# A change to a kernel

A Trainium2 kernel in raw Bass. Each change is traced through the code before it is run; then its result is given, and at the end why.

## The inputs

The reference program's inputs, by name, type and shape:

~~~text
x: float32 [8, 1024, 1024]
ctx_512: float32 [8, 64, 256]
L0_xattn_Wq: float32 [1024, 1024]
L0_xattn_Wkv_expand: float32 [2048, 256]
L0_xattn_Wout: float32 [1024, 1024]
L0_ffn_weight: bfloat16 [1024, 1024]
~~~

## The kernel

This version passes the check below. Parts that the changes do not touch are left out, as marked.

~~~python
from contextlib import ExitStack
import concourse.bass as bass
from concourse import mybir
F32 = mybir.dt.float32
F16 = mybir.dt.float16
BF16 = mybir.dt.bfloat16
U32 = mybir.dt.uint32
ALU = mybir.AluOpType
ACT = mybir.ActivationFunctionType
AX = mybir.AxisListType
ROWS_MAX = bass.bass_isa.ReduceOp.max
P = 128
HD = 64
LN_EPS = 1e-5
E4M3_MAX = 448.0
AMAX_TO = 2.0 ** 13
M_SCALE = 2.0 ** -20
N_SCALE = 2.0 ** -14
XN_SCALE = 2.0 ** 10
# ... lines 20 to 25 stand in the diff
MASKED = -3.0e38
def xattn_ffn_kernel(nc, x, ctx, Wq, Wkv, Wout, Wffn, out):
    B, S, H = x.shape
    SK, L = ctx.shape[1:]
    NH = H // HD
    NP = NH // 2
    CT = H // P
    LT = L // P
    TB = S // P
    T = B * TB
    KEYS = B * SK
    HALF = 512
# ... lines 38 to 40 left out
    with ExitStack() as scope:
        def sb(name, shape, dt):
            return scope.enter_context(nc.sbuf_tensor(name, shape, dt))
        def sem(name):
            return scope.enter_context(nc.semaphore(name))
        x1_dram = nc.dram_tensor("x1_scratch", [T * P, H], F32, kind="Internal").ap()
        kv_dram = nc.dram_tensor("kv_scratch", [2, P, 2 * NP, KEYS], F16, kind="Internal").ap()
        wq_stack = sb("wq_stack", [P, NH, H], F16)
        wo_t = sb("wo_t", [P, 2, NP, H], F16)
        m_buf = sb("m_buf", [P, 2, CT, H], F16)
        n_buf = sb("n_buf", [P, 2, NP, H], F16)
# ... lines 52 to 54 left out
        w8_raw = sb("w8_raw", [P, CT, H], BF16)
        tile_space = sb("tile_space", [P, 13, H], F32)
        xa = [tile_space[:, i, :] for i in (0, 1)]
        xr = [tile_space[:, i, :] for i in (2, 3)]
        xn = xa
        x1 = [tile_space[:, i, :] for i in (6, 7)]
        dev = xr
        sub = tile_space[:, 9, :]
# ... lines 63 to 69 left out
        xt_buf = [halves(i) for i in (5, 8)]
        pt_buf = [halves(i) for i in (10, 11)]
        xt_blocks = [blocks(i) for i in (5, 8)]
        pt_blocks = [blocks(i) for i in (10, 11)]
        ident = sb("ident", [P, P], F32)
        ident_bf = sb("ident_bf", [P, P], BF16)
# ... lines 76 to 81 left out
        from_f16 = sb("from_f16", [P, 4], F32)
        score_scale = sb("score_scale", [P, 1], F32)
        out_scale = sb("out_scale", [P, 1], F32)
        small = sb("small", [P, 16], F32)
        stats_a = sb("stats_a", [P, 2, 6], F32)
        stats_b = sb("stats_b", [P, 2, 6], F32)
        mv_a = [sb(f"mv_a{i}", [P, 2], F32) for i in (0, 1)]
        mv_b = sb("mv_b", [P, 2], F32)
        veps = [sb(f"veps_x{i}", [P, 1], F32) for i in (0, 1)]
# ... lines 91 to 96 stand in the diff
        mean1 = sb("mean1", [P, T], F32)
# ... lines 98 to 105 stand in the diff
        ps_x = scope.enter_context(nc.psum_tensor("ps_x", [P, H], F32))
        ps_p = scope.enter_context(nc.psum_tensor("ps_p", [P, H], F32))
        def flat(t):
            return t[:].rearrange("p a b c -> p (a b c)")
        wq_f = flat(m_buf).bitcast(F32).rearrange("p (j c) -> p j c", c=H)
        wout_f = flat(n_buf).bitcast(F32).rearrange("p (a c) -> p a c", c=H)
        wkv_f = tile_space[:, 8:12, :].rearrange("p a (b l) -> p (a b) l", l=L)
        ctx_f = tile_space[:, 12, :].rearrange("p (a l) -> p a l", l=L)
        wkv_t = tile_space[:, 4:8, :].rearrange("p (a q) r -> p a (q r)", a=LT)
# ... lines 115 to 154 left out
        got_xr = [sem("got_xr0"), sem("got_xr1")]
# ... lines 156 to 162 left out
        p_lo = sem("p_lo")
# ... lines 164 to 166 left out
        grow_free = [sem("grow_free0"), sem("grow_free1")]
        s_full = sem("s_full")
# ... lines 169 to 171 left out
        o_full = sem("o_full")
        x1_ready = sem("x1_ready")
        a_stats = sem("a_stats")
        a_aggr = sem("a_aggr")
        b_stats = sem("b_stats")
        b_aggr = sem("b_aggr")
# ... lines 178 to 181 left out
        kept = sem("kept")
        mean_ready = sem("mean_ready")
        dev_ready = sem("dev_ready")
        x1_done = sem("x1_done")
        x1_stored = [sem("x1_stored0"), sem("x1_stored1")]
# ... lines 187 to 198 stand in the diff
        quant_ready = sem("quant_ready")
        g_done = sem("g_done")
        a_done = sem("a_done")
        got_x1 = [sem(f"got_x1_{i}") for i in range(8)]
# ... lines 203 to 205 left out
        r_ready = sem("r_ready")
        r_full = sem("r_full")
        rt_ready = sem("rt_ready")
        y_full = sem("y_full")
# ... lines 210 to 218 stand in the diff
        x2 = [tile_space[:, i, :] for i in range(X2)]
        flat_n = flat(n_buf)
        v_t, u_t, g_t, a_t = ([flat_n[:, i * 2048:(i + 1) * 2048].bitcast(F32) for i in (k, k + 1)] for k in (0, 2, 4, 6))
        r_t = [tile_space[:, 10, :].bitcast(BF16)[:, i * H:(i + 1) * H] for i in (0, 1)]
        rt_t = [tile_space[:, 11, :].bitcast(BF16)[:, i * H:(i + 1) * H] for i in (0, 1)]
        y_t = [tile_space[:, 12, :].bitcast(BF16)[:, i * H:(i + 1) * H] for i in (0, 1)]
        r_ps = [ps_x[:, 0:HALF].bitcast(BF16), ps_p[:, 0:HALF].bitcast(BF16)]
        y_ps = [ps_s, ps_o]
        slots0 = [ps_s, ps_o, ps_x, ps_p]
        USES0 = 13
        def is_step(tt, n):
# ... lines 230 to 235 stand in the diff
        block = scope.enter_context(nc.Block())
        def batch(eng, b, step, unroll=False):
            step(b, 0, 0, b * TB)
            if unroll:
                for tt in range(1, 5):
                    step(b, tt, tt % 2, b * TB + tt)
            else:
                with eng.Fori(0, 2) as j:
                    step(b, 2 * j + 1, 1, b * TB + 2 * j + 1)
                    step(b, 2 * j + 2, 0, b * TB + 2 * j + 2)
            for tt in range(5, TB):
                step(b, tt, tt % 2, b * TB + tt)
        @block.sync
        def _(sp):
# ... lines 250 to 262 left out
            for i in range(2):
                half = slice(4 * i, 4 * i + 4)
                sp.dma_start(wout_f[:, half, :], wout_rows[:, half, :]).then_inc(got_wout[i], 16)
            def load_x(to, got, t, e):
                sp.dma_start(to[e], x_rows[bass.ds(t * P, P), :]).then_inc(got[e], 16)
# ... lines 268 to 311 left out
            sp.wait_ge(p_lo, 1)
            turn_p(0, 0)
            sp.dma_start(w8_raw[:], Wffn.rearrange("(a p) c -> p a c", p=P)).then_inc(got_w8, 16)
            def next_k(b):
                sp.wait_ge(grow_full[1], uses(b - 1, 0, CT - 1) + 1)
# ... lines 317 to 319 left out
            def next_v(b):
                sp.wait_ge(grow_full[1], uses(b - 1, 1, CT - 1) + 1)
                load_v(lambda s, rows: kv_dram[s, rows, NP:NG, bass.ds(b * SK, SK)])
            def step(b, tt, e, t):
                known = isinstance(t, int)
                if not (known and t == 0):
                    sp.wait_ge(x1_ready, t + 1)
                    sp.dma_start(x1_dram[bass.ds((t - 1) * P, P), :], x1[1 - e]).then_inc(x1_stored[1 - e], 16)
                if is_step(tt, 0) and not (known and t >= T - TB):
                    next_k(b + 1)
                if is_step(tt, 5) and not (known and t >= T - TB):
                    next_v(b + 1)
                if not known or t + 2 < T:
                    sp.wait_ge(x_lo, t + 3)
                    if not known or t + 4 < T:
                        load_x(xa, got_xa, t + 4, e)
                    turn_x(t + 2, e)
                if not known or t + 1 < T:
# ... lines 338 to 347 stand in the diff
                sp.dma_start(x2[i], x1_dram[bass.ds(t * P, P), :]).then_inc(got_x1[i], 16)
            for t in range(2):
                load_x1(t, t)
            for e in range(2):
                sp.wait_ge(x1_stored[e], 16 * (T // 2))
            sp.wait_ge(x1_done, T)
# ... lines 354 to 371 left out
        def _(pool):
            nc.gpsimd.memset(ident[:], 0.0).then_inc(const_made, 1)
# ... lines 374 to 381 left out
            nc.gpsimd.tensor_copy(ident_bf[:], ident[:]).then_inc(const_made, 1)
            nc.gpsimd.memset(flat(v_diag), 0.0).then_inc(diag_zeroed, 1)
            for i in range(2):
                pool.wait_ge(amax_rows, i + 1)
                nc.gpsimd.partition_all_reduce(amax4_all[:, i:i + 1], amax4[:, i:i + 1], P, ROWS_MAX).then_inc(amax_done, 1)
            def inverse_deviation(t, e):
                pool.wait_ge(var_ready, t + 1)
# ... lines 389 to 400 stand in the diff
            pool.wait_ge(var1_ready, 1)
# ... lines 402 to 409 stand in the diff
                    nc.gpsimd.tensor_tensor(x2[i], x2[i], y_t[i % 2], ALU.add).then_inc(sum_ready, 1)
        @block.tensor
        def _(pe):
            use = [0]
# ... lines 414 to 421 left out
            to = next_slot()
            for lt in range(LT):
                for a in range(KEYS // P):
                    mm = nc.tensor.transpose(to[:, (lt * 4 + a) * P:(lt * 4 + a + 1) * P],
                                             ctx_f[:, a, lt * P:(lt + 1) * P], ident[:])
            mm.then_inc(turned, 1)
            def turn_wkv(q):
                pe.wait_ge(got_wkv[q], 16)
                to = next_slot()
                for lt in range(LT):
                    for a in range(4):
                        mm = nc.tensor.transpose(to[:, (lt * 4 + a) * P:(lt * 4 + a + 1) * P],
                                                 wkv_f[:, 4 * q + a, lt * P:(lt + 1) * P], ident[:])
                mm.then_inc(turned, 1)
            def expand(g2):
                to = next_slot()
                for half in range(2):
                    g = 2 * g2 + half
                    for lt in range(LT):
                        mm = nc.tensor.matmul(to[:, half * HALF:(half + 1) * HALF],
                                              wkv_t[:, lt, g * P:(g + 1) * P], ctx_t[:, lt, :],
                                              start=(lt == 0), stop=(lt == LT - 1))
                mm.then_inc(turned, 1)
# ... lines 445 to 450 left out
            def make_m(ct, n):
                to = grow_ps[ct % 2]
                if not is_step(n, 0):
                    pe.wait_ge(grow_free[ct % 2], n)
                for h in range(NH):
                    cols = to[:, h * SK:(h + 1) * SK]
                    w = wq_stack[:, h, ct * P:(ct + 1) * P]
                    nc.tensor.matmul(cols, w, k_hilo[:, h, :], start=True, stop=False)
                    mm = nc.tensor.matmul(cols, w, k_lohi[:, h, :], start=False, stop=True)
                mm.then_inc(grow_full[ct % 2], 1)
            def make_n(j, n):
                to = grow_ps[j % 2]
                pe.wait_ge(grow_free[j % 2], n)
                for i, (vs, ws) in enumerate(PASSES):
                    for half in range(2):
                        cols = slice(half * HALF, (half + 1) * HALF)
# ... lines 467 to 474 stand in the diff
                            mm = nc.tensor.matmul(to[:, cols], left[:, ls, c * P:(c + 1) * P], right[:, rs, c, cols],
                                                  start=(c == 0 and i == 0),
                                                  stop=(c == CT - 1 and i == len(PASSES) - 1))
                    if c == CT - 1:
                        mm.then_inc(full, 1)
                    weave(c + 1)
            def turn(to, tile, full, by=ident):
                for c in range(CT):
                    mm = nc.tensor.transpose(to[:, c * P:(c + 1) * P], tile[:, c * P:(c + 1) * P], by[:])
                mm.then_inc(full, 1)
            def turn_w8(a):
# ... lines 486 to 492 stand in the diff
                n_here = is_step(tt, 0)
                if n_here:
# ... lines 495 to 526 stand in the diff
                to = (ps_s, ps_o)[j % 2]
                for a in range(CT):
                    mm = nc.tensor.transpose(to[:, a * P:(a + 1) * P], wout_f[:, a, j * P:(j + 1) * P], ident[:])
                mm.then_inc(wt_full, 1)
            pe.wait_ge(turned_read, USES0)
# ... lines 532 to 537 left out
            for c in range(CT):
                make_m(c, c // 2)
                if c == 1:
                    pe.wait_ge(wout_sum, CT)
                if c >= 1:
                    turn_wout(c)
            pe.wait_ge(wt_free, NP - 1)
            for k in range(2):
# ... lines 546 to 554 stand in the diff
                if not first:
                    pe.wait_ge(rt_ready, t - 1)
                turn(r_ps[e], r_t[e], r_full, ident_bf)
            def linear(t, e, first, between=lambda: None):
# ... lines 559 to 561 left out
                for c in range(CT):
                    for half in range(2):
                        cols = slice(half * HALF, (half + 1) * HALF)
                        mm = nc.tensor.matmul(y_ps[e][:, cols], rt_t[e][:, c * P:(c + 1) * P], w8_t[:, c, cols],
                                              start=(c == 0), stop=(c == CT - 1))
# ... lines 567 to 572 stand in the diff
            linear(0, 0, True, lambda: turn_r(1, 1, True))
            turn_r(2, 0, False)
            linear(1, 1, True)
            with pe.Fori(1, T // 2 - 1) as j:
                turn_r(2 * j + 1, 1, False)
# ... lines 578 to 584 left out
        def _(act):
            def copy_out(n, to):
                act.wait_ge(turned, n + 1)
                nc.scalar.activation(to, slots0[n % 4][:].rearrange("p (a k) -> p a k", a=2),
                                     ACT.Copy).then_inc(turned_read, 1)
            def split_wq_hi(i):
                pairs = slice(2 * i, 2 * i + 2)
                nc.scalar.activation(wq_nat_hi[:, pairs, :], wq_f[:, pairs, :], ACT.Copy,
                                     scale=to_f16[:, 0:1]).then_inc(wq_hi, 1)
# ... lines 594 to 610 left out
            for i in range(2):
                part = slice(4 * i, 4 * i + 4)
                nc.scalar.activation(k_hi_t[:, part, :], k_f[:, part, :], ACT.Copy, scale=to_f16[:, 1:2]).then_inc(k_hi, 1)
# ... lines 614 to 623 left out
            def take_n(c, n):
                act.wait_ge(grow_full[c % 2], n + 1)
                nc.scalar.activation(n_buf[:, 0, c, :], grow_ps[c % 2][:], ACT.Copy,
                                     scale=N_SCALE).then_inc(grow_hi[c % 2], 1)
            def take_m(c, n):
                act.wait_ge(grow_full[c % 2], n + 1)
                nc.scalar.activation(m_buf[:, 0, c, :], grow_ps[c % 2][:], ACT.Copy,
                                     scale=M_SCALE).then_inc(grow_hi[c % 2], 1)
            def x_high(t, e):
# ... lines 633 to 635 left out
                nc.scalar.activation(x_rows2[:, 0, :], xn[e], ACT.Copy, scale=XN_SCALE).then_inc(x_hi, 1)
            def p_high(t):
                act.wait_ge(p_ready, t + 1)
                if not is_step(t, 0):
                    act.wait_ge(p_turned, 16 * t)
                nc.scalar.activation(p_rows2[:, 0, :], pr, ACT.Copy, scale=P_SCALE).then_inc(p_hi, 1)
            def exponentials(t):
                act.wait_ge(s_read, t + 1)
                nc.scalar.activation(ex, sub, ACT.Exp, scale=score_scale[:]).then_inc(exp_done, 1)
# ... lines 645 to 656 stand in the diff
                                     ACT.Copy).then_inc(w8_read, 1)
            def step(b, tt, e, t):
                known = isinstance(t, int)
                last = known and t >= T - TB
                grow_n = lambda c: take_n(c, uses(b, 1, c))
                if is_step(tt, 0):
                    if known and t == 0:
                        act.wait_ge(kv_stored, 64)
                    for c in range(2):
                        grow_n(c)
                if not (known and t == 0):
                    deviations(t - 1, 1 - e)
# ... lines 669 to 676 stand in the diff
                    for c in range(4, CT):
                        grow_n(c)
                if last and tt >= 1:
                    copy_w8(tt - 1)
                if not known or t + 1 < T:
                    exponentials(t + 1)
                grow = is_step(tt, TB - 2) and not last
                grow_m = lambda c: take_m(c, uses(b + 1, 0, c))
                if grow:
                    grow_m(0)
# ... lines 687 to 692 stand in the diff
            def take_wout(j):
                act.wait_ge(wt_full, j + 1)
                nc.scalar.activation(wo_t[:, 0, j, :], (ps_s, ps_o)[j % 2][:], ACT.Copy,
                                     scale=to_f16[:, 2:3]).then_inc(wt_hi, 1)
            act.wait_ge(scales_made, 3)
            for c in range(CT):
# ... lines 699 to 701 left out
                take_wout(c)
                if c == 4:
                    x_high(0, 0)
            x_high(1, 1)
# ... lines 706 to 717 stand in the diff
                    act.wait_ge(g_done, t - 1)
                nc.scalar.activation(u_t[e], x2[i], ACT.Identity, bias=quant_b20[:, bass.ds(t, 1)],
                                     scale=quant_a20[:, bass.ds(t, 1)]).then_inc(u_ready, 1)
                if e == 0 and not is_step(t, 0):
                    if not first:
                        act.wait_ge(a_done, t - 1)
                    nc.scalar.activation(v_t[e], x2[i], ACT.Identity, bias=quant_b[:, bass.ds(t, 1)],
                                         scale=quant_a[:, bass.ds(t, 1)]).then_inc(v_ready, 1)
            def copy_rt(t, e, first):
# ... lines 727 to 729 left out
                nc.scalar.activation(rt_t[e], r_ps[e], ACT.Copy).then_inc(rt_ready, 1)
            def scaled(t, e, first):
# ... lines 732 to 734 left out
                nc.scalar.activation(y_t[e], y_ps[e][:], ACT.Copy, scale=small[:, 8:9]).then_inc(y_ready, 1)
# ... lines 736 to 756 left out
        def _(dve):
            steps = [0]
            def then(ins):
                steps[0] += 1
                ins.then_inc(dve_step, 1)
                dve.wait_ge(dve_step, steps[0])
            def powers(cols, n):
# ... lines 764 to 768 left out
                nc.vector.reciprocal(to_f16[:, cols], from_f16[:, cols]).then_inc(scales_made, 1)
                dve.wait_ge(scales_made, n)
            for i in range(4):
                dve.wait_ge(got_wq[i], 16)
                nc.vector.tensor_reduce(small[:, 4 + i:5 + i], wq_f[:, 2 * i:2 * i + 2, :], AX.XY, ALU.max,
                                        apply_absolute_value=True).then_inc(dve_step, 1)
            steps[0] = 4
            dve.wait_ge(dve_step, steps[0])
            nc.vector.tensor_reduce(amax4[:, 0:1], small[:, 4:8], AX.X, ALU.max).then_inc(amax_rows, 1)
# ... lines 778 to 812 left out
            def x_low(t, e):
                dve.wait_ge(x_hi, t + 1)
                nc.vector.scalar_tensor_tensor(out=x_rows2[:, 1, :], in0=xn[e], scalar=XN_SCALE, in1=x_rows2[:, 0, :],
                                               op0=ALU.mult, op1=ALU.subtract).then_inc(x_lo, 1)
            def p_low(t):
                dve.wait_ge(p_hi, t + 1)
                nc.vector.scalar_tensor_tensor(out=p_rows2[:, 1, :], in0=pr, scalar=P_SCALE, in1=p_rows2[:, 0, :],
                                               op0=ALU.mult, op1=ALU.subtract).then_inc(p_lo, 1)
            def variance(t, e):
                dve.wait_ge(got_xa[e], (t - e) * 8 + 16)
                for half in range(2):
                    nc.vector.bn_stats(stats_a[:, half, :], xa[e][:, half * HALF:(half + 1) * HALF]).then_inc(a_stats, 1)
                dve.wait_ge(a_stats, 2 * t + 2)
                nc.vector.memset(wait_carrier[:], 0.0)
                nc.vector.bn_aggr(mv_a[e][:], stats_a[:].rearrange("p a b -> p (a b)")).then_inc(a_aggr, 1)
                dve.wait_ge(a_aggr, t + 1)
                nc.vector.tensor_scalar(veps[e][:], mv_a[e][:, 1:2], LN_EPS, None, ALU.add).then_inc(var_ready, 1)
            def normalise(t, e):
                dve.wait_ge(rstd_ready, t + 1)
                nc.vector.tensor_scalar(xn[e], xa[e], mv_a[e][:, 0:1], rstd[e][:], ALU.subtract,
                                        ALU.mult).then_inc(xn_ready, 1)
# ... lines 834 to 837 left out
            def mask_scores(t):
                dve.wait_ge(s_full, t + 1)
                nc.vector.tensor_tensor(heads(ps_s[:]), heads(ps_s[:]),
                                        causal[:].unsqueeze(1).to_broadcast([P, NH, SK]), ALU.add).then_inc(masked, 1)
            def maxima(t, masks=None):
                if masks is None:
                    dve.wait_ge(s_full, t + 1)
                else:
                    dve.wait_ge(masked, masks)
                nc.vector.tensor_reduce(hmax[:], heads(ps_s[:]), AX.X, ALU.max).then_inc(max_done, 1)
                dve.wait_ge(max_done, t + 1)
                nc.vector.tensor_tensor(heads(sub), heads(ps_s[:]), across(hmax[:]), ALU.subtract).then_inc(s_read, 1)
            def sums(t):
                dve.wait_ge(exp_done, t + 1)
                nc.vector.tensor_reduce(hsum[:], heads(ex), AX.X, ALU.add).then_inc(sum_done, 1)
            def probabilities(t):
# ... lines 854 to 856 left out
                nc.vector.tensor_tensor(heads(pr), heads(ex), across(hinv[:]), ALU.mult).then_inc(p_ready, 1)
            def residual(t, e, stored=True):
                dve.wait_ge(o_full, t + 1)
                dve.wait_ge(got_xr[e], (t - e) * 8 + 16)
                if stored:
                    dve.wait_ge(x1_stored[e], (t - e) * 8)
                nc.vector.scalar_tensor_tensor(out=x1[e], in0=ps_o[:], scalar=out_scale[:], in1=xr[e], op0=ALU.mult,
                                               op1=ALU.add).then_inc(x1_ready, 1)
            def statistics(t, e):
                dve.wait_ge(x1_ready, t + 2)
                for half in range(2):
                    nc.vector.bn_stats(stats_b[:, half, :], x1[e][:, half * HALF:(half + 1) * HALF]).then_inc(b_stats, 1)
                dve.wait_ge(b_stats, 2 * t + 2)
                nc.vector.memset(wait_carrier[:], 0.0)
                nc.vector.bn_aggr(mv_b[:], stats_b[:].rearrange("p a b -> p (a b)")).then_inc(b_aggr, 1)
                dve.wait_ge(b_aggr, t + 1)
                nc.vector.tensor_scalar(neg_mean[e][:], mv_b[:, 0:1], -1.0, None, ALU.mult).then_inc(mean_ready, 1)
                nc.vector.tensor_copy(mean1[:, bass.ds(t, 1)], mv_b[:, 0:1]).then_inc(kept, 1)
                nc.vector.tensor_scalar(var1[:, bass.ds(t, 1)], mv_b[:, 1:2], LN_EPS, None, ALU.add).then_inc(kept, 1)
# ... lines 876 to 898 stand in the diff
                ahead = not known or t + 2 < T
                here = is_step(tt, 0)
                grow_n = lambda c: take_n(c, uses(b, 1, c))
                grow_m = lambda c: take_m(c, uses(b + 1, 0, c))
                if not (known and t == 0):
                    residual(t - 1, 1 - e, stored=not (known and t < 3))
# ... lines 905 to 914 left out
                if not (known and t == 0):
                    peak(t - 1, 1 - e)
                if ahead:
                    normalise(t + 2, e)
                if here:
                    grow_n(3)
                if ahead:
                    x_low(t + 2, e)
# ... lines 923 to 930 stand in the diff
                        maxima(t + 1, masks=b + 2)
                    else:
                        maxima(t + 1)
                    sums(t + 1)
                grow = is_step(tt, TB - 2) and not last
                if grow:
                    grow_m(0)
                if not known or t + 1 < T:
                    probabilities(t + 1)
                if grow:
                    grow_m(1)
                if not known or t + 1 < T:
                    p_low(t + 1)
# ... lines 944 to 963 stand in the diff
                                               in1=wo_t[:, 0, j, :], op0=ALU.mult, op1=ALU.subtract).then_inc(wt_free, 1)
            dve.wait_ge(wout_sum, CT)
            nc.vector.tensor_reduce(amax4[:, 2:3], wout_sums[:], AX.X, ALU.add).then_inc(amax_rows, 1)
            powers(slice(2, 4), 3)
            then(nc.vector.tensor_scalar(out_scale[:], from_f16[:, 2:3], from_f16[:, 3:4],
                                         1.0 / (N_SCALE * P_SCALE), ALU.mult, ALU.mult))
            for c in range(CT):
# ... lines 971 to 982 left out
            nc.vector.scalar_tensor_tensor(out=v_lo_t, in0=v_f, scalar=to_f16[:, 3:4], in1=v_hi_t, op0=ALU.mult,
                                           op1=ALU.subtract).then_inc(v_split, 1)
            dve.wait_ge(kv_stored, 32)
            mask_scores(0)
            maxima(0, masks=1)
            sums(0)
# ... lines 989 to 1008 stand in the diff
            then(nc.vector.scalar_tensor_tensor(out=quant_b[:], in0=mean1[:], scalar=-1.0, in1=quant_a[:], op0=ALU.mult,
                                                op1=ALU.mult))
            nc.vector.tensor_scalar(small[:, 8:9], small[:, 6:7], small[:, 4:5], None, ALU.mult).then_inc(dve_step, 1)
            nc.vector.tensor_scalar(quant_a20, quant_a[:], ROUND_SHIFT, None, ALU.mult).then_inc(dve_step, 1)
            steps[0] += 2
            dve.wait_ge(dve_step, steps[0])
            nc.vector.tensor_scalar(quant_b20, quant_b[:], ROUND_SHIFT, None, ALU.mult).then_inc(quant_ready, 1)
            def constant_g(t, e, first=False):
# ... lines 1017 to 1019 left out
                nc.vector.tensor_scalar(g_t[e].bitcast(U32), u_t[e].bitcast(U32), EXPONENT_BITS, HALF_BIT,
                                        ALU.bitwise_and, ALU.bitwise_or).then_inc(g_done, 1)
            def value_v(t, i, first=False):
# ... lines 1023 to 1025 left out
                nc.vector.tensor_scalar(v_t[1], x2[i], quant_a[:, bass.ds(t, 1)], quant_b[:, bass.ds(t, 1)], ALU.mult,
                                        ALU.add).then_inc(v_odd, 1)
            def rounded(t, e, first=False):
# ... lines 1029 to 1031 left out
                nc.vector.scalar_tensor_tensor(out=r_t[e], in0=g_t[e], scalar=ROUND_LEAST, in1=a_t[e], op0=ALU.max,
                                               op1=ALU.subtract).then_inc(r_ready, 1)
            def two_tiles(base, i, before, last=False):
# ... lines 1035 to 1038 left out
                nc.vector.scalar_tensor_tensor(out=a_t[0], in0=g_t[0], scalar=ROUND_LEAST, in1=v_t[0], op0=ALU.max,
                                               op1=ALU.add).then_inc(a_done, 1)
# ... lines 1041 to 1048 left out
                nc.vector.scalar_tensor_tensor(out=a_t[1], in0=g_t[1], scalar=ROUND_LEAST, in1=v_t[1], op0=ALU.max,
                                               op1=ALU.add).then_inc(a_done, 1)
# ... lines 1051 to 1054 left out
            nc.vector.tensor_scalar(v_t[0], x2[0], quant_a[:, 0:1], quant_b[:, 0:1], ALU.mult, ALU.add).then_inc(v_ready, 1)
# ... lines 1056 to 1082 left out
~~~

## The check

Each version is built for the chip and then run in the instruction-level simulator with its race detector on. The run must end, and the outputs must be finite and agree with the reference within bounds. A version can fail by a data race, a semaphore race, a deadlock, NaN or inf, wrong values, a read of memory that it has not written, or a refusal by the build. The simulator fills memory that was never written with NaN and refuses most reads of bytes that still belong to an earlier tile.

## Change 1, to the kernel above

~~~diff
--- before.py
+++ after.py
@@ -20,6 +20,7 @@
 P_SCALE = 2.0 ** 14
 AMAX_FLOOR = 2.0 ** -40
 ROUND_SHIFT = 2.0 ** 20
+ROUND_UNDER = 2.0 ** 20 - 4.0
 ROUND_LEAST = 1.5 * 2.0 ** 14
 EXPONENT_BITS = 0x7F800000
 HALF_BIT = 0x00400000
@@ -91,6 +92,7 @@
         rstd = [sb(f"rstd_x{i}", [P, 1], F32) for i in (0, 1)]
         neg_mean = [sb(f"neg_mean{i}", [P, 1], F32) for i in (0, 1)]
         wait_carrier = sb("wait_carrier", [P, 1], F32)
+        w_amax = sb("w_amax", [P, CT], F32)
         hmax = sb("hmax", [P, NH], F32)
         hsum = sb("hsum", [P, NH], F32)
         hinv = sb("hinv", [P, NH], F32)
@@ -98,8 +100,10 @@
         var1 = sb("var1", [P, T], F32)
         rstd1 = sb("rstd1", [P, T], F32)
         peak1 = sb("peak1", [P, T], F32)
-        quant_a = sb("quant_a", [P, T], F32)
-        quant_b = sb("quant_b", [P, T], F32)
+        quant_ab = sb("quant_ab", [P, 2 * T], F32)
+        quant_a, quant_b = quant_ab[:, 0:T], quant_ab[:, T:2 * T]
+        w_spread = quant_ab[:, 0:P]
+        spread = tile_space[:, 9, 0:P]
         quant_a20, quant_b20 = ident[:, 0:T], ident[:, T:2 * T]
         ps_s = scope.enter_context(nc.psum_tensor("ps_s", [P, H], F32))
         ps_o = scope.enter_context(nc.psum_tensor("ps_o", [P, H], F32))
@@ -187,12 +191,17 @@
         var1_ready = sem("var1_ready")
         rstd1_ready = sem("rstd1_ready")
         got_w8 = sem("got_w8")
+        w_amax_part = sem("w_amax_part")
         w_amax_rows = sem("w_amax_rows")
-        w_amax_done = sem("w_amax_done")
+        w_amax_turned = sem("w_amax_turned")
         w_scale_made = sem("w_scale_made")
         w_quot = sem("w_quot")
+        w_value = sem("w_value")
+        w_magnitude = sem("w_magnitude")
         x_amax_rows = sem("x_amax_rows")
-        x_amax_done = sem("x_amax_done")
+        x_amax_turned = sem("x_amax_turned")
+        o_half = sem("o_half")
+        end_step = sem("end_step")
         w8_ready = sem("w8_ready")
         w8_full = sem("w8_full")
         w8_read = sem("w8_read")
@@ -210,9 +219,6 @@
         y_ready = sem("y_ready")
         sum_ready = sem("sum_ready")
         out_stored = [sem(f"out_stored{i}") for i in range(8)]
-        wq_flat = wq_stack[:].rearrange("p h c -> p (h c)")
-        w_tmp = [wq_flat[:, i * 2048:(i + 1) * 2048].bitcast(F32) for i in range(4)]
-        w8_q = [wq_flat[:, 8192 + i * H:8192 + (i + 1) * H].bitcast(BF16) for i in range(2)]
         w8_t = wo_t[:, 0].bitcast(BF16)
         w8_ps = [ps_p[:, 0:HALF].bitcast(BF16), ps_x[:, 0:HALF].bitcast(BF16)]
         X2 = 8
@@ -230,6 +236,8 @@
             return isinstance(tt, int) and tt == n
         QUAD = CT // 2
         grow_ps = [ps_p, ps_x]
+        AMAX_AT = {(0, 5): (0, 1), (0, 7): (2, 3), (1, 5): (4, 5), (1, 7): (6, 7)}
+        QUANT_AT = {(3 + a // 2, 2 + a % 2 * 2): a for a in range(CT)}
         def uses(b, grown, c):
             return b * CT + grown * QUAD + c // 2
         PASSES = ((0, 0), (0, 1), (1, 0))
@@ -338,10 +346,8 @@
                     sp.wait_ge(p_lo, t + 2)
                     load_x(xr, got_xr, t + 1, 1 - e)
                     turn_p(t + 1, 1 - e)
-            batch(sp, 0, step)
-            with sp.Fori(1, B - 1) as b:
-                batch(sp, b, step)
-            batch(sp, B - 1, step, unroll=True)
+            for b in range(B):
+                batch(sp, b, step, unroll=(b == B - 1))
             sp.wait_ge(x1_ready, T + 1)
             sp.dma_start(x1_dram[(T - 1) * P:T * P, :], x1[(T - 1) % 2]).then_inc(x1_stored[(T - 1) % 2], 16)
             def load_x1(t, i):
@@ -389,12 +395,7 @@
                 nc.gpsimd.tensor_tensor(rstd[e][:], veps[e][:], minus_half[:, 0:1], ALU.pow).then_inc(rstd_ready, 1)
             pool.wait_ge(amax_rows, 3)
             nc.gpsimd.partition_all_reduce(amax4_all[:, 2:4], amax4[:, 2:4], P, ROWS_MAX).then_inc(amax_done, 1)
-            with pool.Fori(0, TB // 2) as j:
-                inverse_deviation(2 * j, 0)
-                inverse_deviation(2 * j + 1, 1)
-            pool.wait_ge(w_amax_rows, 1)
-            nc.gpsimd.partition_all_reduce(small[:, 1:2], small[:, 0:1], P, ROWS_MAX).then_inc(w_amax_done, 1)
-            with pool.Fori(TB // 2, T // 2) as j:
+            with pool.Fori(0, T // 2) as j:
                 inverse_deviation(2 * j, 0)
                 inverse_deviation(2 * j + 1, 1)
             old, new = slice(0, T - TB), slice(T - TB, T)
@@ -402,8 +403,6 @@
             nc.gpsimd.tensor_tensor(rstd1[:, old], var1[:, old], minus_half[:, old], ALU.pow).then_inc(rstd1_ready, 1)
             pool.wait_ge(var1_ready, 2)
             nc.gpsimd.tensor_tensor(rstd1[:, new], var1[:, new], minus_half[:, new], ALU.pow).then_inc(rstd1_ready, 1)
-            pool.wait_ge(x_amax_rows, 1)
-            nc.gpsimd.partition_all_reduce(small[:, 3:4], small[:, 2:3], P, ROWS_MAX).then_inc(x_amax_done, 1)
             with pool.Fori(0, T // X2) as q:
                 for i in range(X2):
                     pool.wait_ge(y_ready, q * X2 + i + 1)
@@ -467,8 +466,9 @@
                         mm = nc.tensor.matmul(to[:, cols], v_diag[:, vs, j, :], wo_t[:, ws, j, cols],
                                               start=(i == 0), stop=(i == len(PASSES) - 1))
                 mm.then_inc(grow_full[j % 2], 1)
-            def split_product(to, left, right, full, weave=lambda c: None):
+            def split_product(to, left, right, full, weave=lambda c: None, ready=lambda c: None):
                 for c in range(CT):
+                    ready(c)
                     for i, (ls, rs) in enumerate(PASSES):
                         for half in range(2):
                             cols = slice(half * HALF, (half + 1) * HALF)
@@ -486,7 +486,7 @@
                 pe.wait_ge(w8_ready, a + 1)
                 if a >= 2:
                     pe.wait_ge(w8_read, a - 1)
-                turn(w8_ps[a % 2], w8_q[a % 2], w8_full, ident_bf)
+                turn(w8_ps[a % 2], w8_raw[:, a, :], w8_full, ident_bf)
             def step(b, tt, e, t):
                 known = isinstance(t, int)
                 last = known and t >= T - TB
@@ -495,32 +495,46 @@
                     pe.wait_ge(got_v, 64 * b + 64)
                 if not known or t + 1 < T:
                     m_last = is_step(tt, TB - 1)
-                    if m_last:
-                        for k in range(2):
-                            pe.wait_ge(grow_free[k], uses(b + 1, 0, CT - 2) + (k == 0))
                     pe.wait_ge(x_turned, 16 * t + 32)
                     pe.wait_ge(s_read, t + 1)
                     def between(c):
                         if n_here and c < CT:
                             make_n(c, uses(b, 1, c))
-                        if m_last and c == CT - 1:
-                            pe.wait_ge(grow_free[1], uses(b + 1, 0, CT - 1) + 1)
+                    def m_chunk(c):
+                        if m_last:
+                            pe.wait_ge(grow_free[c % 2], uses(b + 1, 0, c) + 1)
                     between(0)
-                    split_product(ps_s, xt_buf[1 - e], m_buf, s_full, between)
+                    split_product(ps_s, xt_buf[1 - e], m_buf, s_full, between, m_chunk)
                 if last and tt >= 1:
                     turn_w8(tt - 1)
-                if n_here:
-                    for k in range(2):
-                        pe.wait_ge(grow_free[k], uses(b, 1, CT - 1) + 1)
+                if b == 2 and is_step(tt, 5):
+                    pe.wait_ge(w_amax_rows, 1)
+                    nc.tensor.transpose(ps_x[:, 0:P], w_spread, ident[:]).then_inc(w_amax_turned, 1)
                 pe.wait_ge(p_turned, 16 * t + 16)
                 pe.wait_ge(x1_ready, t + 1)
                 if is_step(tt, TB - 2) and not last:
                     pe.wait_ge(got_k, 128 * b + 256)
+                    if b == 2:
+                        pe.wait_ge(w_scale_made, 1)
+                    if b >= 3:
+                        pe.wait_ge(w8_ready, 2 * (b - 2))
                     def next_m(c):
                         make_m(c - 1, uses(b + 1, 0, c - 1))
                     split_product(ps_o, pt_buf[e], n_buf, o_full, next_m)
+                elif known and t == T - 1:
+                    for half in range(2):
+                        cols = slice(half * HALF, (half + 1) * HALF)
+                        for c in range(CT):
+                            for i, (ls, rs) in enumerate(PASSES):
+                                mm = nc.tensor.matmul(ps_o[:, cols], pt_buf[e][:, ls, c * P:(c + 1) * P],
+                                                      n_buf[:, rs, c, cols], start=(c == 0 and i == 0),
+                                                      stop=(c == CT - 1 and i == len(PASSES) - 1))
+                        mm.then_inc((o_half, o_full)[half], 1)
                 else:
-                    split_product(ps_o, pt_buf[e], n_buf, o_full)
+                    def n_chunk(c):
+                        if n_here:
+                            pe.wait_ge(grow_free[c % 2], uses(b, 1, c) + 1)
+                    split_product(ps_o, pt_buf[e], n_buf, o_full, ready=n_chunk)
             def turn_wout(j):
                 if j >= 2:
                     pe.wait_ge(wt_free, j - 1)
@@ -546,9 +560,8 @@
                 pe.wait_ge(grow_free[k], QUAD)
             pe.wait_ge(x_turned, 16)
             split_product(ps_s, xt_buf[0], m_buf, s_full)
-            with pe.Fori(0, B - 1) as b:
-                batch(pe, b, step)
-            batch(pe, B - 1, step, unroll=True)
+            for b in range(B):
+                batch(pe, b, step, unroll=(b == B - 1))
             turn_w8(CT - 1)
             def turn_r(t, e, first):
                 pe.wait_ge(r_ready, t + 1)
@@ -567,6 +580,8 @@
                     if c == CT // 2:
                         between()
                 mm.then_inc(y_full, 1)
+            pe.wait_ge(x_amax_rows, 1)
+            nc.tensor.transpose(ps_x[:, 0:P], spread, ident[:]).then_inc(x_amax_turned, 1)
             pe.wait_ge(w8_read, CT)
             pe.wait_ge(x1_ready, T + 1)
             turn_r(0, 0, True)
@@ -645,12 +660,16 @@
             def deviations(t, e):
                 act.wait_ge(mean_ready, t + 1)
                 nc.scalar.activation(dev[e], x1[e], ACT.Abs, bias=neg_mean[e][:]).then_inc(dev_ready, 1)
-            def quotients(a):
-                if a == 0:
-                    act.wait_ge(w_scale_made, 1)
-                else:
+            def quotients(a, t):
+                act.wait_ge(w_scale_made, 1)
+                act.wait_ge(p_lo, t + 1)
+                if a > 0:
                     act.wait_ge(w8_ready, a)
-                nc.scalar.activation(w_tmp[0], w8_raw[:, a, :], ACT.Copy, scale=small[:, 5:6]).then_inc(w_quot, 1)
+                nc.scalar.activation(sub, w8_raw[:, a, :], ACT.Copy, scale=small[:, 5:6]).then_inc(w_quot, 1)
+            def w_magnitudes(a, t):
+                act.wait_ge(w_value, a + 1)
+                act.wait_ge(p_lo, t + 2)
+                nc.scalar.activation(sub, ps_p[:], ACT.Abs, scale=ROUND_UNDER).then_inc(w_magnitude, 1)
             def copy_w8(a):
                 act.wait_ge(w8_full, a + 1)
                 nc.scalar.activation(w8_t[:, :, a * P:(a + 1) * P], w8_ps[a % 2].rearrange("p (c o) -> p c o", c=CT),
@@ -669,8 +688,9 @@
                 if is_step(tt, 0):
                     for c in range(2, 4):
                         grow_n(c)
-                if last:
-                    quotients(tt)
+                piece = QUANT_AT.get((b, tt))
+                if piece is not None:
+                    quotients(piece, t)
                 if not known or t + 2 < T:
                     x_high(t + 2, e)
                 if is_step(tt, 0):
@@ -687,6 +707,8 @@
                     grow_m(1)
                 if not known or t + 1 < T:
                     p_high(t + 1)
+                if piece is not None:
+                    w_magnitudes(piece, t)
                 if grow:
                     for c in range(2, CT):
                         grow_m(c)
@@ -706,12 +728,9 @@
             nc.scalar.activation(v_hi_t, v_f, ACT.Copy, scale=to_f16[:, 3:4]).then_inc(v_hi, 1)
             exponentials(0)
             p_high(0)
-            batch(act, 0, step)
-            with act.Fori(1, B - 1) as b:
-                batch(act, b, step)
-            batch(act, B - 1, step, unroll=True)
+            for b in range(B):
+                batch(act, b, step, unroll=True)
             copy_w8(CT - 1)
-            deviations(T - 1, 1)
             def values(t, i, e, first):
                 act.wait_ge(got_x1[i], (t - i) * (16 // X2) + 16)
                 if not first:
@@ -876,23 +895,19 @@
             def peak(t, e):
                 dve.wait_ge(dev_ready, t + 1)
                 nc.vector.tensor_reduce(peak1[:, bass.ds(t, 1)], dev[e], AX.X, ALU.max).then_inc(x1_done, 1)
-            def round_e4m3(rounded, v, u, g, s):
-                then(nc.vector.tensor_scalar(g.bitcast(U32), u.bitcast(U32), EXPONENT_BITS, HALF_BIT,
-                                             ALU.bitwise_and, ALU.bitwise_or))
-                then(nc.vector.scalar_tensor_tensor(out=s, in0=g, scalar=ROUND_LEAST, in1=v, op0=ALU.max, op1=ALU.add))
-                return nc.vector.scalar_tensor_tensor(out=rounded, in0=g, scalar=ROUND_LEAST, in1=s, op0=ALU.max,
-                                                      op1=ALU.subtract)
-            def quantise_w8(a):
+            def w_values(a):
                 SPLIT16 = 2.0 ** 8 + 1.0
-                w, s, v, u = w_tmp
                 dve.wait_ge(w_quot, a + 1)
-                then(nc.vector.scalar_tensor_tensor(out=s, in0=w, scalar=SPLIT16, in1=w, op0=ALU.mult, op1=ALU.subtract))
-                then(nc.vector.scalar_tensor_tensor(out=v, in0=w, scalar=SPLIT16, in1=s, op0=ALU.mult, op1=ALU.subtract))
-                then(nc.vector.tensor_scalar(u, v, ROUND_SHIFT, None, ALU.mult))
-                if a >= 2:
-                    dve.wait_ge(w8_full, a - 1)
-                round_e4m3(w8_q[a % 2], v, u, w, s).then_inc(w8_ready, 1)
-                dve.wait_ge(w8_ready, a + 1)
+                then(nc.vector.scalar_tensor_tensor(out=ps_x[:], in0=sub, scalar=SPLIT16, in1=sub, op0=ALU.mult,
+                                                    op1=ALU.subtract))
+                nc.vector.scalar_tensor_tensor(out=ps_p[:], in0=sub, scalar=SPLIT16, in1=ps_x[:], op0=ALU.mult,
+                                               op1=ALU.subtract).then_inc(w_value, 1)
+            def w_rounded(a):
+                dve.wait_ge(w_magnitude, a + 1)
+                then(nc.vector.scalar_tensor_tensor(out=ps_x[:], in0=sub, scalar=ROUND_LEAST, in1=ps_p[:],
+                                                    op0=ALU.max, op1=ALU.add))
+                nc.vector.scalar_tensor_tensor(out=w8_raw[:, a, :], in0=sub, scalar=ROUND_LEAST, in1=ps_x[:],
+                                               op0=ALU.max, op1=ALU.subtract).then_inc(w8_ready, 1)
             def step(b, tt, e, t):
                 known = isinstance(t, int)
                 last = known and t >= T - TB
@@ -923,8 +938,9 @@
                 if here:
                     for c in range(4, CT):
                         grow_n(c)
-                if last and tt < TB - 1:
-                    quantise_w8(tt)
+                piece = QUANT_AT.get((b, tt))
+                if piece is not None:
+                    w_values(piece)
                 if not known or t + 1 < T:
                     if is_step(tt, TB - 1):
                         mask_scores(t + 1)
@@ -944,20 +960,25 @@
                 if grow:
                     for c in range(2, CT):
                         grow_m(c)
-                if known and t == 3:
+                if piece is not None:
+                    w_rounded(piece)
+                for a in AMAX_AT.get((b, tt), ()):
                     dve.wait_ge(got_w8, 16)
-                    nc.vector.tensor_reduce(small[:, 0:1], w8_raw[:], AX.XY, ALU.max,
-                                            apply_absolute_value=True).then_inc(w_amax_rows, 1)
-                if known and t == 6:
-                    dve.wait_ge(w_amax_done, 1)
+                    nc.vector.tensor_reduce(w_amax[:, a:a + 1], w8_raw[:, a, :], AX.X, ALU.max,
+                                            apply_absolute_value=True).then_inc(w_amax_part, 1)
+                if (b, tt) == (2, 0):
+                    dve.wait_ge(w_amax_part, CT)
+                    then(nc.vector.tensor_reduce(small[:, 0:1], w_amax[:], AX.X, ALU.max))
+                    nc.vector.tensor_copy(w_spread, small[:, 0:1].to_broadcast([P, P])).then_inc(w_amax_rows, 1)
+                if (b, tt) == (2, 5):
+                    dve.wait_ge(w_amax_turned, 1)
+                    then(nc.vector.tensor_reduce(small[:, 1:2], ps_x[:, 0:P], AX.X, ALU.max))
                     then(nc.vector.tensor_scalar(small[:, 4:5], small[:, 1:2], 1.0 / E4M3_MAX, 1e-12, ALU.mult, ALU.max))
                     nc.vector.reciprocal(small[:, 5:6], small[:, 4:5]).then_inc(w_scale_made, 1)
                 if last:
                     if tt == 1:
                         dve.wait_ge(kept, 2 * (T - TB))
                         nc.vector.tensor_copy(small[:, 15:16], mv_b[:, 0:1]).then_inc(var1_ready, 1)
-                    if tt == TB - 1:
-                        quantise_w8(tt)
             def take_wout(j):
                 dve.wait_ge(wt_hi, j + 1)
                 nc.vector.scalar_tensor_tensor(out=wo_t[:, 1, j, :], in0=(ps_s, ps_o)[j % 2][:], scalar=to_f16[:, 2:3],
@@ -989,20 +1010,44 @@
             probabilities(0)
             p_low(0)
             nc.vector.memset(wait_carrier[:], 0.0).then_inc(x1_ready, 1)
-            batch(dve, 0, step, unroll=True)
-            with dve.Fori(1, B - 1) as b:
-                batch(dve, b, step)
-            batch(dve, B - 1, step, unroll=True)
-            residual(T - 1, 1)
-            statistics(T - 1, 1)
-            dve.wait_ge(kept, 2 * T)
-            nc.vector.tensor_copy(small[:, 15:16], mv_b[:, 0:1]).then_inc(var1_ready, 1)
-            peak(T - 1, 1)
+            for b in range(B):
+                batch(dve, b, step, unroll=True)
+            edge = small[:, 8:12]
+            dve.wait_ge(got_xr[1], (T - 2) * 8 + 16)
+            dve.wait_ge(x1_stored[1], (T - 2) * 8)
+            for half in range(2):
+                cols = slice(half * HALF, (half + 1) * HALF)
+                dve.wait_ge((o_half, o_full)[half], (1, T)[half])
+                nc.vector.scalar_tensor_tensor(out=x1[1][:, cols], in0=ps_o[:, cols], scalar=out_scale[:],
+                                               in1=xr[1][:, cols], op0=ALU.mult,
+                                               op1=ALU.add).then_inc((end_step, x1_ready)[half], 1)
+                dve.wait_ge((end_step, x1_ready)[half], (1, T + 1)[half])
+                nc.vector.bn_stats(stats_b[:, half, :], x1[1][:, cols]).then_inc(b_stats, 1)
+                for k, what in enumerate((ALU.max, ALU.min)):
+                    nc.vector.tensor_reduce(edge[:, 2 * k + half:2 * k + half + 1], x1[1][:, cols], AX.X,
+                                            what).then_inc(end_step, 1)
+            dve.wait_ge(b_stats, 2 * T)
+            nc.vector.memset(wait_carrier[:], 0.0)
+            nc.vector.bn_aggr(mv_b[:], stats_b[:].rearrange("p a b -> p (a b)")).then_inc(b_aggr, 1)
+            dve.wait_ge(b_aggr, T)
+            nc.vector.tensor_scalar(var1[:, T - 1:T], mv_b[:, 1:2], LN_EPS, None, ALU.add).then_inc(var1_ready, 1)
+            nc.vector.tensor_copy(mean1[:, T - 1:T], mv_b[:, 0:1]).then_inc(kept, 1)
+            dve.wait_ge(end_step, 5)
+            nc.vector.tensor_tensor(edge[:, 0:1], edge[:, 0:1], edge[:, 1:2], ALU.max).then_inc(end_step, 1)
+            nc.vector.tensor_tensor(edge[:, 2:3], edge[:, 2:3], edge[:, 3:4], ALU.min).then_inc(end_step, 1)
+            dve.wait_ge(end_step, 7)
+            nc.vector.tensor_tensor(edge[:, 0:1], edge[:, 0:1], mv_b[:, 0:1], ALU.subtract).then_inc(end_step, 1)
+            nc.vector.tensor_tensor(edge[:, 2:3], mv_b[:, 0:1], edge[:, 2:3], ALU.subtract).then_inc(end_step, 1)
+            dve.wait_ge(end_step, 9)
+            nc.vector.tensor_tensor(peak1[:, T - 1:T], edge[:, 0:1], edge[:, 2:3], ALU.max).then_inc(x1_done, 1)
             dve.wait_ge(rstd1_ready, 2)
             dve.wait_ge(x1_done, T)
-            then(nc.vector.tensor_tensor(quant_a20, peak1[:], rstd1[:], ALU.mult))
-            nc.vector.tensor_reduce(small[:, 2:3], quant_a20, AX.X, ALU.max).then_inc(x_amax_rows, 1)
-            dve.wait_ge(x_amax_done, 1)
+            then(nc.vector.tensor_tensor(quant_a[:], peak1[:], rstd1[:], ALU.mult))
+            then(nc.vector.tensor_reduce(small[:, 2:3], quant_a[:], AX.X, ALU.max))
+            nc.vector.tensor_copy(spread, small[:, 2:3].to_broadcast([P, P])).then_inc(x_amax_rows, 1)
+            dve.wait_ge(x_amax_turned, 1)
+            then(nc.vector.tensor_reduce(small[:, 3:4], ps_x[:, 0:P], AX.X, ALU.max))
+            dve.wait_ge(kept, 2 * T - 1)
             then(nc.vector.tensor_scalar(small[:, 6:7], small[:, 3:4], 1.0 / E4M3_MAX, 1e-12, ALU.mult, ALU.max))
             then(nc.vector.reciprocal(small[:, 7:8], small[:, 6:7]))
             then(nc.vector.tensor_scalar(quant_a[:], rstd1[:], small[:, 7:8], None, ALU.mult))
~~~

### Trace

1. Hunks in order.
- Constants: `ROUND_UNDER` = 2^20 − 4.
- SBUF: adds `w_amax`. `quant_a`, `quant_b` become views of `quant_ab`; `w_spread` is `quant_ab[:, 0:P]`, `spread` is `tile_space[:, 9, 0:P]`.
- Semaphores: adds `w_amax_part`, `w_amax_turned`, `w_value`, `w_magnitude`, `x_amax_turned`, `o_half`, `end_step`; drops two `*_done`. Drops `w_tmp`, `w8_q`. Adds `AMAX_AT`, `QUANT_AT`.
- SP: batches become Python loops.
- Pool: both late `partition_all_reduce` calls go.
- PE: `split_product` gains `ready`; `turn_w8` reads `w8_raw`; two max transposes go into `ps_x[:, 0:P]`; the last output product is split by halves.
- ACT: `quotients` and `w_magnitudes` write `sub`; `deviations(T - 1, 1)` goes.
- DVE: `w_values` and `w_rounded` use `ps_x`, `ps_p`; the tail for tile T−1 is rewritten.

2. Sizes. `ident[:, T:2 * T]` bounds T by 64, and `w_spread` needs 2T ≥ 128, so T = 64. Eight final pieces with `turn_w8(tt - 1)` plus one after the batches fit TB = 8, B = 8. `QUANT_AT` then gives (3,2)→0, (3,4)→1, … (6,4)→7, all before batch 7. Space growth is small: `w_amax` is 32 bytes a partition.

3. Weight maximum. DVE reduces pieces 0..7 at (0,5), (0,7), (1,5), (1,7), each after `got_w8`. At (2,0) it waits `w_amax_part` 8, reduces, and copies the value across `w_spread`, which is its first write. Could PE at (2,5) hit live `ps_x`? At tt = 0 `n_chunk` waited `grow_free` for every c, so make_n's results are read. DVE reads `ps_x` at the end of (2,5), and make_m at (2,6) is held by `pe.wait_ge(w_scale_made, 1)`. Every row of the transpose holds all partitions' values, so the maximum is global.

4. Quantising piece 0, t = 26. ACT waits `p_lo` 27, so the use of `sub` and the probabilities for tile 26 are finished, then writes `sub`. DVE waits `w_quot` 1, writes `ps_x`, waits its own step, and writes `ps_p`. The operands are one SBUF and one PSUM tensor, so the Trainium skill's limit of one PSUM tensor input for a VectorE instruction is kept. DVE then reuses `sub` in `maxima(27)`, after its own reads. ACT's `w_magnitudes` waits `w_value` 1 and `p_lo` 28, and DVE's `w_rounded` waits `w_magnitude` 1. `p_low(27)` stands before that DVE wait, so no cycle forms. PE's make_m at (3,6) waits `w8_ready` 2; at (6,6) it waits 8. Both match the pieces produced.

5. Do the values hold without the exponent mask? `v` has 16 significant bits, m in [2^15, 2^16). |v|·(2^20 − 4) in its own ulps is 256m − round(m/1024). A tie has m = 4096k + 2048, giving 256m − 4k − 2, which is even, so ties still go to even. At m = 65535 the product is 320 ulps below the next binade, and the addend is at most 16. At m = 2^15 the product falls into the lower, finer binade, where the addition is exact. The clamp at `ROUND_LEAST` keeps ulp 2^-9. The sign convention is unchanged. Values close as right.

6. Per-chunk waits. At tt = 7, `m_chunk(c)` waits `uses(b + 1, 0, c) + 1`. For b = 0, c = 7 this is 8 + 3 + 1 = 12, the count after that chunk. `n_chunk` at b = 7, c = 7 waits 56 + 4 + 3 + 1 = 64. Both cover the chunk about to be read.

7. The tail for tile 63. `o_half` fires after columns 0:512, one 2 KiB bank; PE writes the other bank while DVE reads the first. `end_step` runs 1, then 3 after half 0's reductions, 5 after half 1's, then 7 and 9, as waited. `x1_ready` reaches 65. `kept` reaches 126 + 1 = 127 = 2T − 1. max(max − mean, mean − min) equals the peak deviation.

8. Is Pool's read of `var1[:, new]` covered? The old `dve.wait_ge(kept, 2 * T)` before `var1_ready` is gone; the second increment now rides on the write of column 63 alone. Columns 57..62 were written by earlier DVE instructions, after the `kept` wait of 112. Their order for Pool rests on DVE finishing in queue order. The Trainium skill calls that queue strict FIFO but does not say that a later completion vouches for an earlier write. This is left as a possible weakness.

9. Second transpose into `ps_x`. After the batches PE issues `turn_w8(CT - 1)`, a = 7, into `w8_ps[1]` = `ps_x[:, 0:HALF]`. ACT reads that in `copy_w8(7)` and raises `w8_read` to 8. PE then runs `pe.wait_ge(x_amax_rows, 1)`, the transpose into `ps_x[:, 0:P]`, and only afterwards `pe.wait_ge(w8_read, CT)`. Before the transpose PE has waited `w8_read` only to 6, inside `turn_w8(7)`. The bytes overlap: columns 0..127 of one bank.

10. Could `x_amax_rows` imply that ACT finished `copy_w8(7)`? It is raised by DVE after `x1_done` T and `rstd1_ready` 2. The last ACT signal needed there is `dev_ready` 63 from `deviations(62, 0)`, in ACT's step 63. `copy_w8(7)` comes later on ACT. The call that used to follow it, `deviations(T - 1, 1)`, is removed; DVE's old `peak(T - 1, 1)` waited on it and is removed too. Pool's powers wait on `var1_ready`, from DVE. DVE's tail waits on `o_half`, `o_full`, `got_xr`, `x1_stored` and its own counters. No path leads from `copy_w8(7)` to the transpose. PE may therefore overwrite `ps_x` while ACT reads it, in the same bank and quadrants, which the Trainium skill's PSUM page says the hardware does not arbitrate. The usual delay through the DVE tail is timing, not order.

11. Remaining places. `spread` reuses slot 9 after the last `sub` user. `ident` is still intact when PE uses it, as the product now goes to `quant_a` and `quant_a20` is written after `x_amax_turned`. `turn_r(0, 0, True)` rewrites `ps_x` only after `r_ready`, which follows DVE's read of the maximum.

12. Weighing. No deadlock, illegal operand or wrong number was found. The ACT read in `copy_w8(7)` and the PE transpose of `spread` into `ps_x` stand unordered in every run, since the `w8_read` wait is one instruction too late. The `var1` ordering of step 8 is only possible, and is of the same kind. The forecast is a data race on `ps_x`.

Verdict before the run: it fails with a data race (chance of passing: 14 in 100).

### Result

The version failed with a data race.

~~~text
PsumBankConflict: PSUM bank conflict (core 0): PE WRITE(ps_x) and the earlier Activation READ(ps_x) both use PSUM bank 4, partitions 0-31, and nothing orders them: the earlier instruction is Activation instruction #443 and engine PE is only synchronized with Activation instructions through #441.
Prior Instruction I-10680 : ACT Activation wait:S[w8_full]>=8 out=[dt.bfloat16@wo_t_set+896:[[16384, 128], [1024, 8], [1, 128]]] in=[dt.bfloat16@ps_x_set:[[2048, 128], [1, 1024]], 0, 1, 0] func=ActivationFunctionType.Copy  update:S[w8_read]++1
Current Instruction I-9457 :  PE Matmult wait:S[x_amax_rows]>=1 out=[dt.float32@ps_x_set:[[1024, 128], [1, 128]]] in=[dt.float32@ident_set:[[128, 128], [1, 128]], dt.float32@tile_space_set+9216:[[13312, 128], [1, 128]]] start_tensor_calc=True stop_tensor_calc=True is_transpose=True tile_size=(128, 128) tile_position=(0, 0)  update:S[x_amax_turned]++1
~~~

## Trying a fix

Steps 9 and 10 found this: Activation #443, waiting w8_full>=8, is `copy_w8(7)`; PE, waiting x_amax_rows>=1, knows Activation only through #441. The `w8_read` wait must precede the transpose. Step 8's `var1` weakness gets back its `kept` wait.

~~~diff
--- before.py
+++ after.py
@@ -581,7 +581,7 @@
                         between()
                 mm.then_inc(y_full, 1)
+            pe.wait_ge(w8_read, CT)
             pe.wait_ge(x_amax_rows, 1)
             nc.tensor.transpose(ps_x[:, 0:P], spread, ident[:]).then_inc(x_amax_turned, 1)
-            pe.wait_ge(w8_read, CT)
             pe.wait_ge(x1_ready, T + 1)
             turn_r(0, 0, True)
@@ -1031,4 +1031,5 @@
             nc.vector.bn_aggr(mv_b[:], stats_b[:].rearrange("p a b -> p (a b)")).then_inc(b_aggr, 1)
             dve.wait_ge(b_aggr, T)
+            dve.wait_ge(kept, 2 * (T - 1))
             nc.vector.tensor_scalar(var1[:, T - 1:T], mv_b[:, 1:2], LN_EPS, None, ALU.add).then_inc(var1_ready, 1)
             nc.vector.tensor_copy(mean1[:, T - 1:T], mv_b[:, 0:1]).then_inc(kept, 1)
~~~

`w8_read` reaches 8 only when `copy_w8(7)` has read `ps_x`, and that copy needs only `turn_w8(7)`, which PE issued earlier, so the moved wait cannot deadlock. The `kept` wait asks for 126, supplied by tiles 0 to 62, and the 127th increment follows it on the same engine. The remaining risk is a later fault in the left-out lines or in the rewritten tail that the first message hid. Chance of passing: 87 in 100.

The patched version passed the check.

The patched version passed; it was not run on a chip. Moving the `w8_read` wait cures the fault and keeps the PE transpose. The added `kept` wait makes DVE wait for the writes of columns 56 to 62 of `var1` before the second increment of `var1_ready`. The forecast's "that copy needs only `turn_w8(7)`" is false: on ACT the copy also stands behind `deviations(62, 0)`, which waits `mean_ready` 63. That wait does not depend on the transpose.

## Why change 1 failed

The deciding rule is in the Trainium skill's PSUM page: two engines on one bank and quadrant must be ordered. An actual overlap raises an error and can corrupt the read. In the first kernel `pe.wait_ge(w8_read, CT)` preceded the next printed `ps_x` write, `turn_r(0, 0, True)`. Whether the long DVE tail always lets the copy finish first on a chip is not run.

The trace in hindsight. The forecast was right, by the right cause. Steps 9 and 10 decided it, and both hold.

Recounted: 12 and 64 in step 6; 127 and 65 in step 7; 320 in step 5.

Step 8 is incomplete: 112 counts cover columns 0..55, so column 56 also rested on DVE order. The patched version waits for 126 counts, which cover columns 0..62, before the second increment of `var1_ready`. The failing run's message names only the `ps_x` pair, so it does not show step 8's doubt to be a fault. Step 2's B = 8 and TB = 8 are inferred from index patterns.

To carry over. When a new write is added to a PSUM bank and quadrant that another engine still reads, check that the write is ordered after that engine's last read, by a wait for that read's increment or by another chain of waits. If removed calls on that reader (here `deviations(T - 1, 1)`) had carried later signals, check that another wait still covers its final read.
